# A change to a kernel

A Trainium2 kernel in raw Bass. Each change is traced through the code before it is run; then its result is given, and at the end why.

## The inputs

From the reference program:

~~~python
kernel_name = 'mk_cond_seq_d1_seqx_r4_b30a02'
~~~

The reference program's inputs, by name, type and shape:

~~~text
x: float32 [2, 1024, 256]
cond_1024: float32 [2, 256]
L0_cond_norm1_w: float32 [256]
L0_cond_film1_w: float32 [256, 512]
L0_cond_film1_b: float32 [512]
L0_cond_q_w: float32 [256, 256]
L0_cond_q_b: float32 [256]
L0_cond_k_w: float32 [256, 256]
L0_cond_k_b: float32 [256]
L0_cond_v_w: float32 [256, 256]
L0_cond_v_b: float32 [256]
L0_cond_proj_w: float32 [256, 256]
L0_cond_proj_b: float32 [256]
L0_cond_norm2_w: float32 [256]
L0_cond_film2_w: float32 [256, 512]
L0_cond_film2_b: float32 [512]
L0_cond_mlp_w1: float32 [256, 1024]
L0_cond_mlp_b1: float32 [1024]
L0_cond_mlp_w2: float32 [1024, 256]
L0_cond_mlp_b2: float32 [256]
~~~

## The kernel

This version passes the check below. Parts that the changes do not touch are left out, as marked.

~~~python
from contextlib import ExitStack
import concourse.bass as bass
from concourse import mybir
F32 = mybir.dt.float32
F32R = mybir.dt.float32r
ALU = mybir.AluOpType
ACT = mybir.ActivationFunctionType
AX_X = mybir.AxisListType.X
ds = bass.ds
P = 128
HI, LO = 0, 1
PASSES = [(LO, HI), (HI, LO), (HI, HI)]
EPS = 1e-6
NORM, FB, VB, B1 = (0, 8), (2, 10), 6, 14
NVEC = 22
def film_block_kernel(nc, x, vectors, rows, qk_weights, vp_weights, k_w, film1_wT, film2_wT, out_bias,
                      mlp_w1, mlp_w2, out):
    B, N, D = x.shape
    H = mlp_w1.shape[2]
    DT = D // P
    HT = H // P
    KT = N // P
    TILES = B * KT
    GT = 4
    GW = GT * P
    GROUPS = TILES // GT
    SCALE = float(D) ** -0.5
    LAG = 4
    EARLY = 4
    Q = 32
    QT = P // Q
    VW = D + 2
    assert (B, D, GROUPS, TILES % 2, GW) == (2, 256, 4, 0, 512)
    KW = D + 2
    ctx = ExitStack()
    with ctx:
        def sb(name, shape, dt=F32):
            return ctx.enter_context(nc.sbuf_tensor(name, shape, dt))
        def sem(name):
            return ctx.enter_context(nc.semaphore(name))
        psum = ctx.enter_context(nc.psum_tensor("psum", [P, 8, 512], F32))
        x_rows = sb("x_rows", [P, TILES, D])
        hT = sb("hT", [P, 2, DT, B * N], F32R)
        G_all = sb("G_all", [P, TILES, 2, DT, P], F32R)
        V_all = sb("V_all", [P, TILES, 2, D], F32R)
# ... lines 46 to 51 left out
        keys_first = sb("keys_first", [P, 2, QT, KT, Q])
        crossing = nc.dram_tensor("crossing", [TILES, P, N], F32)
        rows_crossing = nc.dram_tensor("rows_crossing", [GROUPS, P, GT * D], F32)
        xn = sb("xn", [P, GT, D])
        h_full = sb("h_full", [P, DT, GW])
        ident = sb("ident", [P, P])
        vcol = sb("vcol", [P, NVEC])
        add_row = sb("add_row", [P, 2, D])
        coef = sb("coef", [P, 2, B, 2 * DT])
        film_sum = sb("film_sum", [P, 2, B, 2 * DT])
        small = sb("small", [P, 8])
        sumsq = sb("sumsq", [P, 2 * TILES])
        meansq = sb("meansq", [P, 2 * TILES])
# ... lines 65 to 71 left out
        at = [0]
        def weight(width):
            part = raw[:, at[0]:at[0] + DT * width]
            at[0] += DT * width
            return part.rearrange("p (t n) -> p t n", t=DT)
        qk_raw, wvT, wp = weight(D + KW), weight(D), weight(D)
        wqT, wkT = qk_raw[:, :, 0:D], qk_raw[:, :, D:]
        QK_END, VP_END = DT * (D + KW), at[0]
        film_wT = [weight(2 * D).rearrange("p t n -> p (t n)").rearrange("p (k d) -> p k d", d=D) for _ in range(2)]
        cond_rows = [keys_first[:, 0, :, :, :].rearrange("p a k n -> p (a k n)")[:, 0:B * D].rearrange(
            "p (r n) -> p r n", n=D), xn[:, 0:B, :]]
        turned = [turned_even[:, :], raw[:, VP_END:VP_END + N]]
        w1_raw, w2_raw = raw[:, 0:DT * H], raw[:, 0:HT * D]
        turned_rows = raw[:, 0:GT * D]
        columns_first = raw[:, GT * D:2 * GT * D].rearrange("p (a d j n) -> p a d j n", a=QT, d=DT, j=GT)
        flat_probs = probs[:, :, :].rearrange("p a n -> p (a n)")
        bv_wide = flat_probs[:, 0:DT * P].rearrange("p (t n) -> p t n", t=DT)
        wk = flat_probs[:, 256:256 + DT * D].rearrange("p (t n) -> p t n", t=DT)
        bias_rows = flat_probs[:, 768:768 + 2 * D].rearrange("p (r n) -> p r n", n=D)
        gelu_full = flat_probs[:, 0:1024].rearrange("p (a n) -> p a n", a=2)
        gelu = G_all[:, :, :, :, :].rearrange("p t a d n -> p (t a d n)").rearrange(
            "p (m a n) -> p m a n", m=HT, a=2)
# ... lines 94 to 98 left out
        w2_parts = w2[:, :, :, :].rearrange("p t a n -> p a t n")
        def bank(i, w=512):
            return psum[:, i, 0:w]
        vec_in, wvp_in, rows_in, w1_in = map(sem, ("vec_in", "wvp_in", "rows_in", "w1_in"))
        w2_in = [sem(f"w2_in{n}") for n in range(4)]
        wqk_in = [sem(f"wqk_in{e}") for e in range(DT)]
        film_in = [sem("film1_in"), sem("film2_in")]
# ... lines 106 to 110 left out
        half_added = sem("half_added")
        rows_turned, rows_out, columns_in = sem("rows_turned"), sem("rows_out"), sem("columns_in")
        zeroed, ident_ready, ones_ready = sem("zeroed"), sem("ident_ready"), sem("ones_ready")
        k_in, wide_in, film_sums = sem("k_in"), sem("wide_in"), sem("film_sums")
        shift_ready, coef_ready = sem("shift_ready"), sem("coef_ready")
        qk_done, qk_hi, qk_ready = sem("qk_done"), sem("qk_hi"), sem("qk_ready")
        vp_done, vp_hi, vp_ready = sem("vp_done"), sem("vp_hi"), sem("vp_ready")
        bias_ready = sem("bias_ready")
        wide_ready, addrow_done, addrow_ready = sem("wide_ready"), sem("addrow_done"), sem("addrow_ready")
# ... lines 120 to 122 left out
        xT_done, h_done, h_hi, h_ready = sem("xT_done"), sem("h_done"), sem("h_hi"), sem("h_ready")
        G_done, G_hi, G_ready = sem("G_done"), sem("G_hi"), sem("G_ready")
        V_done, V_hi, V_ready = sem("V_done"), sem("V_hi"), sem("V_ready")
# ... lines 126 to 130 left out
        key_terms, bias2_added, bias_scaled = map(sem, ("key_terms", "bias2_added", "bias_scaled"))
# ... lines 132 to 137 left out
        def _(sp):
            def load(dst, src, done):
                sp.dma_start(dst, src).then_inc(done, 16)
            def load_x(g):
                b, t = divmod(g * GT, KT)
                load(x_rows[:, g * GT:(g + 1) * GT, :], x_v[:, b, t:t + GT, :], x_in[g])
            load(x_rows[:, 0:GT // 2, :], x_v[:, 0, 0:GT // 2, :], x_half_in)
            load(x_rows[:, GT // 2:GT, :], x_v[:, 0, GT // 2:GT, :], x_in[0])
            for e in range(DT):
                load(qk_raw[:, e, :], qk_weights[:, e, :], wqk_in[e])
            load(vcol[:, :], vectors, vec_in)
            load(cond_rows[0], rows[0:B, :].partition_broadcast(P), wide_in)
            load(film_wT[0], film1_wT, film_in[0])
            load(raw[:, QK_END:VP_END], vp_weights, wvp_in)
            load_x(1)
            load(wk, k_w, k_in)
            load(bias_rows[:, :, :], rows[B:B + 2, :].partition_broadcast(P), k_in)
            load(add_row[:, :, :], out_bias.partition_broadcast(P), rows_in)
            load_x(2)
            load_x(3)
            load(film_wT[1], film2_wT, film_in[1])
            sp.wait_ge(addrow_done, 1)
            load(w1_raw.rearrange("p (t n) -> p t n", t=DT), mlp_w1, w1_in)
            sp.wait_ge(coef_ready, B)
            sp.wait_ge(xT_done, GROUPS)
            load(cond_rows[1], rows[0:B, :].partition_broadcast(P), wide_in)
            for t in range(TILES):
                if 5 <= t < 9:
                    sp.wait_ge(mlp_ready, t - 4)
                    load(w2_raw[:, (t - 5) * 512:(t - 4) * 512].rearrange("p (t n) -> p t n", n=D),
                         mlp_w2[:, (t - 5) * 2:(t - 4) * 2, :], w2_in[t - 5])
                sp.wait_ge(turned_out[t % 2], 16 * (t // 2 + 1))
                if t >= 2:
                    sp.wait_ge(probsT_ready, t - 1)
                for q in range(QT):
                    sp.dma_start(
# ... lines 174 to 176 left out
            def cross_rows(g):
                sp.wait_ge(rows_turned, g)
                sp.dma_start(rows_crossing[g, :, :], turned_rows).then_inc(rows_out, 16)
                sp.wait_ge(rows_out, 16 * g)
                sp.wait_ge(h_done, DT * (GROUPS + g))
                for q in range(QT):
                    sp.dma_start(
                        columns_first[q * Q:(q + 1) * Q, :, :, :, :].rearrange("p a d j n -> p a (d j n)"),
                        rows_crossing[g, :, q * GT * DT * Q:(q + 1) * GT * DT * Q].rearrange("(a p) n -> p a n", p=Q),
                    ).then_inc(columns_in, 16)
            def store_rows(g):
                b, first = divmod(g * GT, KT)
                for j, end in ((0, 2), (2, 3), (3, 4)) if g == GROUPS - 1 else ((0, 2), (2, 4)):
                    sp.wait_ge(rows_done, TILES + g * GT + end)
                    sp.dma_start(out_v[:, b, first + j:first + end, :],
                                 x_rows[:, g * GT + j:g * GT + end, :]).then_inc(stored, 16)
# ... lines 193 to 196 left out
            for g in range(1, GROUPS):
                store_rows(g)
            sp.wait_ge(stored, 16 * (TILES // 2 + 1))
        @block.gpsimd
        def _(pool):
            pool.memset(ident[:, :], 0.0).then_inc(zeroed, 1)
            pool.memset(power[:, :], -0.5).then_inc(ones_ready, 1)
            pool.wait_ge(zeroed, 1)
            pool.affine_select(out=ident[:, :], in_=ident[:, :], compare_op=ALU.not_equal, fill=1.0,
                               base=0, pattern=[[-1, P]], channel_multiplier=1).then_inc(ident_ready, 1)
            pool.wait_ge(ones_ready, 1)
            def inverse_rms(n):
                cols = ds(n * GT, GT)
                pool.wait_ge(sq_done, n + 1)
                if n < GROUPS:
                    pool.wait_ge(dve_sq_done, n + 1)
                pool.tensor_scalar(meansq[:, cols], sumsq[:, cols], 1.0 / D, EPS, ALU.mult, ALU.add
                                   ).then_inc(mean_done, 1)
                pool.wait_ge(mean_done, n + 1)
                pool.tensor_tensor(rstd[:, cols], meansq[:, cols], power[:, :], ALU.pow).then_inc(rstd_done, 1)
            def high_columns(n, g):
                for d in range(DT):
                    pool.wait_ge(h_done, n * DT + d + 1)
                    pool.tensor_scalar(hT[:, HI, d, g * GW:(g + 1) * GW], h_full[:, d, :], 1.0, 0.0, ALU.mult, ALU.add
                                       ).then_inc(h_hi, 1)
            def normed_rows(n, tiles):
                pool.wait_ge(rstd_done, n + 1)
                for j in tiles:
                    t = n * GT + j
                    pool.tensor_scalar(xn[:, j, :], x_rows[:, t, :], rstd[:, t:t + 1], 0.0, ALU.mult, ALU.add
                                       ).then_inc(xn_done, 1)
            inverse_rms(0)
            normed_rows(0, range(GT // 2, GT))
            pool.wait_ge(vec_in, 16)
            pool.wait_ge(ident_ready, 1)
            for d in range(DT):
                pool.tensor_scalar(bv_wide[:, d, :], ident[:, :], 0.0, vcol[:, VB + d:VB + d + 1], ALU.mult, ALU.add
                                   ).then_inc(wide_ready, 1)
            for g in range(1, GROUPS):
                if g > 2:
                    inverse_rms(g)
                high_columns(g - 1, g - 1)
                if g <= 2:
                    inverse_rms(g)
                pool.wait_ge(xT_done, g)
                normed_rows(g, range(GT if g > 1 else GT - 1))
            high_columns(GROUPS - 1, GROUPS - 1)
            def split_weights(src, dst, chunk, first):
                pool.tensor_scalar(dst[:, HI], src, 1.0, 0.0, ALU.mult, ALU.add).then_inc(mlp_hi, 1)
                pool.wait_ge(mlp_hi, first + chunk + 1)
                pool.tensor_tensor(dst[:, LO], src, dst[:, HI].bitcast(F32), ALU.subtract).then_inc(mlp_ready, 1)
            def split_w1(chunk):
                s = slice(chunk * 512, chunk * 512 + 512)
                split_weights(w1_raw[:, s], w1_flat[:, :, s], chunk, 0)
            def split_w2(chunk):
                tiles = slice(2 * chunk, 2 * chunk + 2)
                split_weights(w2_raw.rearrange("p (t n) -> p t n", n=D)[:, tiles, :], w2_parts[:, :, tiles, :], chunk, 4)
            def second_bias(t):
                row = x_rows[:, ds(t, 1), :].rearrange("p t n -> p (t n)")
                pool.tensor_tensor(row, row, add_row[:, 1, :], ALU.add).then_inc(bias2_added, 1)
            pool.wait_ge(addrow_ready, 1)
            pool.wait_ge(xn_done, TILES)
# ... lines 259 to 286 left out
        def _(act):
            def squares(g, tiles=GT):
                act.wait_ge(x_in[g] if g > 0 else x_half_in, 16)
                for j in range(tiles):
                    t = g * GT + j
                    last = act.activation(V_all[:, t, 0, :], x_rows[:, t, :], ACT.Square,
                                          accum_out=sumsq[:, t:t + 1])
                last.then_inc(sq_done, 1)
            def columns(n, which, b, first=0):
                act.wait_ge(xT_done, n + 1)
                for d in range(DT):
                    act.activation(h_full[:, d, :], bank(first + d), ACT.Identity, bias=coef[:, which, b, DT + d],
                                   scale=coef[:, which, b, d]).then_inc(h_done, 1)
            def high_G(g):
                for d in range(DT):
                    act.wait_ge(G_done, DT * g + d + 1)
                    act.activation(G_all[:, g * GT:(g + 1) * GT, HI, d, :],
                                   bank(2 + d).rearrange("p (t n) -> p t n", t=GT), ACT.Identity,
                                   bias=small[:, d:d + 1]).then_inc(G_hi, 1)
            def high_V(g, tiles=range(GT)):
                for j in tiles:
                    act.wait_ge(V_done, GT * g + j + 1)
                    act.copy(V_all[:, g * GT + j, HI, :], bank(4 + j, D)).then_inc(V_hi, 1)
            squares(0, GT // 2)
            for i in range(DT):
                act.wait_ge(qk_done, i + 1)
                act.activation(qk_w[:, HI, i, :], bank(4 + i, D), ACT.Copy, scale=SCALE).then_inc(qk_hi, 1)
                act.activation(vp_w[:, HI, i, D:VW], bank(4 + i)[:, D:VW], ACT.Copy, scale=SCALE).then_inc(qk_hi, 1)
            act.wait_ge(coef_ready, 1)
            columns(0, 0, slice(0, 1))
            squares(1, GT // 2)
            act.wait_ge(vp_done, 1)
            act.copy(vp_w[:, HI, :, 0:D], bank(6).rearrange("p (t n) -> p t n", t=DT)).then_inc(vp_hi, 1)
            squares(2, GT // 2)
            act.wait_ge(bias_scaled, 1)
            high_G(0)
            for g in range(1, GROUPS):
                act.wait_ge(h_ready, DT * g)
                act.wait_ge(coef_ready, g // 2 + 1)
                columns(g, 0, slice(g // 2, g // 2 + 1))
                high_V(g - 1)
# ... lines 328 to 330 left out
            def exp(t):
                parity = t % 2
                act.wait_ge(exp_bias_ready, t + 1)
                if t >= 2:
                    act.wait_ge(blocks_turned, t - 1)
                act.activation(probs[:, parity, :], psum[:, 2 * parity:2 * parity + 2, :].rearrange("p a n -> p (a n)"),
                               ACT.Exp, bias=exp_bias[:, t:t + 1], scale=1.0,
                               accum_out=row_sum[:, t:t + 1]).then_inc(exp_done, 1)
            def crossed_hi(t):
                act.wait_ge(keys_in[t % 2], 16 * QT * (t // 2 + 1))
                if t == 0:
                    act.wait_ge(V_done, TILES)
                if t >= 2:
                    act.wait_ge(attn_done, t - 1)
                act.copy(probsT[:, t % 2, HI, :, :].rearrange("p k (a n) -> p k a n", n=Q),
                         keys_first[:, t % 2, :, :, :].rearrange("p a k n -> p k a n")).then_inc(probsT_hi, 1)
            def store_turned(t):
                act.wait_ge(blocks_turned, t + 1)
                act.dma_start(crossing[t, :, :], turned[t % 2]).then_inc(turned_out[t % 2], 16)
            def squares_after(g, tiles=range(GT), place=lambda j: xn[:, j, :]):
                act.wait_ge(rows_done, g * GT + GT)
                if g <= 1:
# ... lines 353 to 407 left out
            def mlp(g):
                for m in range(0 if g else EARLY, HT):
                    gelu_tile(g, m, g > 0)
                    if m == 5 and g + 1 < GROUPS:
                        columns_after(g + 1)
                    if m == 6 and g + 2 < GROUPS:
                        squares_after(g + 2)
            for g in range(GROUPS):
                mlp(g)
        @block.vector
        def _(dve):
            def film_products(f, b, place, parts=range(2 * DT)):
                for k in parts:
                    dve.tensor_tensor_reduce(place(b * 2 * DT + k), film_wT[f][:, k, :], cond_rows[f][:, b, :], 1.0, 0.0,
                                             ALU.mult, ALU.add, film_sum[:, f, b, k:k + 1]).then_inc(film_sums, 1)
            def coefficients(f, b):
                n = f * B + b + 1
                dve.wait_ge(film_sums, 2 * DT * n)
                if n == 1:
                    dve.wait_ge(vec_in, 16)
                dve.tensor_tensor(coef[:, f, b, :], film_sum[:, f, b, :], vcol[:, FB[f]:FB[f] + 2 * DT], ALU.add
                                  ).then_inc(shift_ready, 1)
                dve.wait_ge(shift_ready, n)
                dve.scalar_tensor_tensor(out=coef[:, f, b, 0:DT], in0=coef[:, f, b, 0:DT], scalar=1.0,
                                         in1=vcol[:, NORM[f]:NORM[f] + DT], op0=ALU.add, op1=ALU.mult
                                         ).then_inc(coef_ready, 1)
            def normed_rows(n, t, tiles=range(GT)):
                dve.wait_ge(rstd_done, n + 1)
                for j in tiles:
                    dve.tensor_scalar(xn[:, j, :], x_rows[:, ds(t + j, 1), :].rearrange("p t n -> p (t n)"),
                                      rstd[:, ds(n * GT + j, 1)], None, ALU.mult).then_inc(xn_done, 1)
            def turn_rows(g):
                dve.wait_ge(xn_done, TILES + GT * (g + 1))
                dve.wait_ge(mlp_ready, 8)
                if g > 1:
                    dve.wait_ge(rows_out, 16 * (g - 1))
                dve.transpose(turned_rows.rearrange("p (q d j n) -> p d j q n", q=QT, d=DT, j=GT),
                              xn[:, :, :].rearrange("p j (d q n) -> p d j q n", d=DT, q=QT)).then_inc(rows_turned, 1)
            def squares(g):
                dve.wait_ge(x_in[g], 16)
                for t in range(g * GT + GT // 2, (g + 1) * GT):
                    last = dve.tensor_tensor_reduce(V_all[:, t, 0, :], x_rows[:, t, :], x_rows[:, t, :], 1.0, 0.0,
                                                    ALU.mult, ALU.add, sumsq[:, t:t + 1])
                last.then_inc(dve_sq_done, 1)
            def low_columns(n, tokens, parts=range(DT)):
                for d in parts:
                    dve.wait_ge(h_hi, n * DT + (d + 1))
                    dve.tensor_tensor(hT[:, LO, d, tokens], h_full[:, d, :], hT[:, HI, d, tokens].bitcast(F32),
                                      ALU.subtract).then_inc(h_ready, 1)
            def g_place(part):
                return lambda n: G_all[:, n, part, :, :].rearrange("p t n -> p (t n)")
            squares(0)
            normed_rows(0, 0, range(GT // 2))
            dve.wait_ge(wide_in, 16)
            dve.wait_ge(film_in[0], 16)
            film_products(0, 0, g_place(LO))
            coefficients(0, 0)
            for i in range(DT):
                dve.wait_ge(qk_hi, 2 * i + 2)
                for w, cols in ((qk_w[:, :, i, :], slice(0, D)), (vp_w[:, :, i, D:VW], slice(D, VW))):
                    dve.scalar_tensor_tensor(out=w[:, LO, :], in0=bank(4 + i)[:, cols], scalar=SCALE,
                                             in1=w[:, HI, :].bitcast(F32), op0=ALU.mult, op1=ALU.subtract
                                             ).then_inc(qk_ready, 1)
            squares(1)
            low_columns(0, slice(0, GW))
            dve.wait_ge(k_in, 32)
            bq, bk = bias_rows[:, 0, :], bias_rows[:, 1, :]
            for n, (a, b) in enumerate([(wk[:, j, :], bq) for j in range(DT)] + [(bk, bq)]):
                dve.tensor_tensor_reduce(g_place(HI)(n), a, b, 1.0, 0.0,
                                         ALU.mult, ALU.add, small[:, n:n + 1]).then_inc(bias_ready, 1)
            dve.wait_ge(vp_hi, 1)
            dve.tensor_tensor(vp_w[:, LO, :, 0:D], bank(6).rearrange("p (t n) -> p t n", t=DT),
                              vp_w[:, HI, :, 0:D].bitcast(F32), ALU.subtract).then_inc(vp_ready, 1)
            dve.wait_ge(xT_done, 1)
            normed_rows(1, GT, range(GT - 1, GT))
            dve.wait_ge(addrow_done, 1)
            dve.wait_ge(rows_in, 16)
            dve.tensor_tensor(add_row[:, 0, :], bank(7, D), add_row[:, 0, :], ALU.add).then_inc(addrow_ready, 1)
            dve.wait_ge(bias_ready, DT + 1)
            dve.tensor_scalar(small[:, 0:DT + 1], small[:, 0:DT + 1], SCALE, None, ALU.mult).then_inc(bias_scaled, 1)
            dve.wait_ge(bias_scaled, 1)
            def low_G(g):
                for d in range(DT):
                    dve.wait_ge(G_hi, DT * g + d + 1)
                    dve.scalar_tensor_tensor(out=G_all[:, g * GT:(g + 1) * GT, LO, d, :],
                                             in0=bank(2 + d).rearrange("p (t n) -> p t n", t=GT),
                                             scalar=small[:, d:d + 1],
                                             in1=G_all[:, g * GT:(g + 1) * GT, HI, d, :].bitcast(F32),
                                             op0=ALU.add, op1=ALU.subtract).then_inc(G_ready, 1)
            def low_V(g, tiles=range(GT)):
                for j in tiles:
                    t = g * GT + j
                    dve.wait_ge(V_hi, t + 1)
                    dve.tensor_tensor(V_all[:, t, LO, :], bank(4 + j, D), V_all[:, t, HI, :].bitcast(F32),
                                      ALU.subtract).then_inc(V_ready, 1)
            def group_terms(g):
                dve.tensor_scalar(key_term[:, g * GT:(g + 1) * GT], psum[:, 4:8, D:D + 1].rearrange("p a n -> p (a n)"),
                                  small[:, 2:3], None, ALU.add).then_inc(key_terms, 1)
            def late_place(n):
                return V_all[:, TILES - GT + n % GT, LO, :]
            film_products(0, 1, late_place)
            coefficients(0, 1)
            squares(2)
            low_G(0)
            for g in range(1, GROUPS):
                low_columns(g, slice(g * GW, (g + 1) * GW))
                low_V(g - 1)
                group_terms(g - 1)
                if g == 1:
                    squares(3)
                low_G(g)
            def row_maximum(t):
                col, parity = slice(t, t + 1), t % 2
                dve.wait_ge(scores_done, t + 1)
                dve.reduce_max(row_max[:, col], psum[:, 2 * parity:2 * parity + 2, :].rearrange("p a n -> p (a n)"),
                               AX_X, negate=True).then_inc(max_done, 1)
                dve.wait_ge(max_done, t + 1)
                dve.tensor_scalar(exp_bias[:, col], row_max[:, col], key_term[:, col], key_term[:, col],
                                  ALU.subtract, ALU.add).then_inc(exp_bias_ready, 1)
            def turn_blocks(t):
                dve.wait_ge(exp_done, t + 1)
                if t >= 2:
                    dve.wait_ge(turned_out[t % 2], 16 * (t // 2))
                dve.transpose(turned[t % 2].rearrange("p (q k n) -> p k q n", q=QT, k=KT),
                              probs[:, t % 2, :].rearrange("p (k q n) -> p k q n", k=KT, q=QT)
                              ).then_inc(blocks_turned, 1)
            def crossed_lo(t):
                dve.wait_ge(probsT_hi, t + 1)
                hi, lo = (probsT[:, t % 2, part, :, :].rearrange("p k (a n) -> p k a n", n=Q) for part in (HI, LO))
                dve.tensor_tensor(lo, keys_first[:, t % 2, :, :, :].rearrange("p a k n -> p k a n"),
                                  hi.bitcast(F32), ALU.subtract).then_inc(probsT_ready, 1)
            def add_attention(t):
                col = slice(t, t + 1)
                dve.wait_ge(attn_done, t + 1)
                dve.reciprocal(row_inv[:, col], row_sum[:, col]).then_inc(inv_done, 1)
                dve.wait_ge(inv_done, t + 1)
                dve.wait_ge(residual_ready, t + 1)
                dve.scalar_tensor_tensor(out=x_rows[:, t, :], in0=bank(6 + t % 2, D), scalar=row_inv[:, col],
                                         in1=x_rows[:, t, :], op0=ALU.mult, op1=ALU.add).then_inc(rows_done, 1)
            for t in range(TILES):
                if 2 <= t < LAG:
# ... lines 549 to 561 left out
                    turn_blocks(t)
                if t >= LAG:
                    add_attention(t - LAG)
                if LAG <= t < LAG + 2 * DT * B:
                    b, k = divmod(t - LAG, 2 * DT)
                    if t == LAG:
                        dve.wait_ge(film_in[1], 16)
                        dve.wait_ge(wide_in, 32)
                    film_products(1, b, lambda n: h_full[:, 0, 0:D], (k,))
                    if k == 2 * DT - 1:
                        coefficients(1, b)
                if t in (TILES - 5, TILES - 4):
                    normed_rows(GROUPS, 0, range(2) if t == TILES - 5 else range(2, GT))
                if t == TILES - 1:
# ... lines 576 to 582 left out
            def gelu_low(g, m):
                n = g * HT + m
                dve.wait_ge(gelu_done, n * 2 + 2)
                dve.tensor_tensor(gelu[:, m, LO, :], gelu_full[:, m % 2, :], gelu[:, m, HI, :].bitcast(F32),
                                  ALU.subtract).then_inc(gelu_ready, 1)
# ... lines 588 to 596 left out
            def finished_rows(g):
                for j in range(GT):
                    dve.wait_ge(mlp_done, g * GT + (j + 1))
                    dve.wait_ge(bias2_added, g * GT + (j + 1))
                    row = x_rows[:, g * GT + j, :]
                    if g < GROUPS - 1:
                        dve.tensor_tensor(row, bank(4 + j)[:, D:2 * D], row, ALU.add).then_inc(half_added, 1)
                        dve.wait_ge(half_added, g * GT + (j + 1))
                    dve.tensor_tensor(row, bank(4 + j, D), row, ALU.add).then_inc(rows_done, 1)
            def mlp(g):
                for m in range(0 if g else EARLY, HT):
                    gelu_low(g, m)
                    if m == 0 and g + 1 < GROUPS:
                        turn_rows(g + 1)
                    if m == 0:
                        finished_rows(g - 1)
                    if m == 6 and g + 1 < GROUPS:
                        low_columns(g + (GROUPS + 1), slice(g * GW + GW, g * GW + 2 * GW))
                    if m == HT - 1 and g + 2 < GROUPS:
                        normed_rows(g + (GROUPS + 2), g * GT + 2 * GT)
# ... lines 617 to 620 left out
        def _(pe):
            def transpose_rows(n, first=0):
                pe.wait_ge(xn_done, n * GT + GT)
                for d in range(DT):
                    for j in range(GT):
                        last = pe.transpose(bank(first + d)[:, j * P:(j + 1) * P], xn[:, j, d * P:(d + 1) * P], ident[:, :])
                last.then_inc(xT_done, 1)
            def split_matmul(dst, stationary, moving, tiles):
                n = len(tiles) * len(PASSES)
                for a, b in PASSES:
                    for k in tiles:
                        n -= 1
                        last = pe.matmul(dst, stationary(a, k), moving(b, k),
                                         start=(n == len(tiles) * len(PASSES) - 1), stop=(n == 0))
                return last
            def project_g(g):
                if g > 0:
                    pe.wait_ge(G_ready, DT * g)
                s = slice(g * GW, (g + 1) * GW)
                pe.wait_ge(h_hi, DT * (g + 1))
                for j in range(DT):
                    for k in range(DT):
                        pe.matmul(bank(2 + j), qk_w[:, LO, k, j * P:(j + 1) * P], hT[:, HI, k, s],
                                  start=(k == 0), stop=False)
                pe.wait_ge(h_ready, DT * (g + 1))
                for j in range(DT):
                    for part in (LO, HI):
                        for k in range(DT):
                            last = pe.matmul(bank(2 + j), qk_w[:, HI, k, j * P:(j + 1) * P], hT[:, part, k, s],
                                             start=False, stop=(part == HI and k == DT - 1))
                    last.then_inc(G_done, 1)
            def project_v(g, tiles=range(GT)):
                for j in tiles:
                    if g > 0:
                        pe.wait_ge(V_ready, GT * (g - 1) + j + 1)
                        if j == 0:
                            pe.wait_ge(key_terms, g)
                    t = g * GT + j
                    split_matmul(bank(4 + j, VW), lambda a, k: hT[:, a, k, t * P:(t + 1) * P],
                                 lambda b, k: vp_w[:, b, k, :], range(DT)).then_inc(V_done, 1)
            for e in range(DT):
                pe.wait_ge(wqk_in[e], 16)
                for i in range(DT):
                    last = pe.matmul(bank(4 + i, KW), wqT[:, e, i * P:(i + 1) * P], wkT[:, e, :],
                                     start=(e == 0), stop=(e == DT - 1))
                    if e == DT - 1:
                        last.then_inc(qk_done, 1)
            pe.wait_ge(ident_ready, 1)
            transpose_rows(0)
            pe.wait_ge(wvp_in, 16)
            for i in range(DT):
                for e in range(DT):
                    last = pe.matmul(bank(6)[:, i * D:(i + 1) * D], wvT[:, e, i * P:(i + 1) * P], wp[:, e, :],
                                     start=(e == 0), stop=(e == DT - 1))
            last.then_inc(vp_done, 1)
            pe.wait_ge(wide_ready, DT)
            for e in range(DT):
                last = pe.matmul(bank(7, D), bv_wide[:, e, :], wp[:, e, :], start=(e == 0), stop=(e == DT - 1))
            last.then_inc(addrow_done, 1)
            def scores(t):
                if t >= 2:
                    pe.wait_ge(exp_done, t - 1)
                for half in range(2):
                    keys = slice(t // KT * N + half * 512, t // KT * N + half * 512 + 512)
                    last = split_matmul(bank(2 * (t % 2) + half), lambda a, k: G_all[:, t, a, k, :],
                                        lambda s, k: hT[:, s, k, keys], range(DT))
                last.then_inc(scores_done, 1)
            def attention(t):
                pe.wait_ge(probsT_ready, t + 1)
                if t == 0:
                    pe.wait_ge(key_terms, GROUPS)
                    pe.wait_ge(V_ready, TILES)
                if t >= 2:
                    pe.wait_ge(rows_done, t - 1)
                n = 0
                for k in range(KT):
                    for a, s in PASSES:
                        last = pe.matmul(bank(6 + t % 2, D), probsT[:, t % 2, a, k, :], V_all[:, t // KT * KT + k, s, :],
                                         start=(n == 0), stop=(n == KT * len(PASSES) - 1))
                        n += 1
                last.then_inc(attn_done, 1)
            pe.wait_ge(qk_ready, 2 * DT)
            for g in range(GROUPS):
                project_g(g)
                if g + 1 < GROUPS:
                    pe.wait_ge(h_done, DT * (g + 1))
                    transpose_rows(g + 1)
                else:
# ... lines 709 to 719 left out
            project_v(GROUPS - 1, range(2, GT))
            for t in range(3, TILES):
                scores(t)
                if t >= LAG:
                    attention(t - LAG)
                if t == TILES - 3:
                    transpose_rows(GROUPS, 4)
            def hidden(g, m, before=True):
                n = g * HT + m
                if before:
                    pe.wait_ge(gelu_done, n * 2 - 2)
                split_matmul(bank(2 + m % 2), lambda a, k: w1[:, a, k, m * P:(m + 1) * P],
                             lambda b, k: hT[:, b, k, ds(g * GW, GW)], range(DT)).then_inc(hidden_done, 1)
            def project_hidden(g, m, before=True):
                pe.wait_ge(gelu_ready, g * HT + (m + 1))
                for j in range(GT):
# ... lines 736 to 749 left out
                    if m == HT - 1:
                        last.then_inc(mlp_done, 1)
            def mlp(g, before):
                for m in range(HT):
                    if before or m >= EARLY:
                        if m == 0:
                            pe.wait_ge(h_ready, g * DT + DT * (GROUPS + 1))
                        hidden(g, m)
                    if m >= 2:
                        project_hidden(g, m - 2, before)
                    elif before:
                        project_hidden(g - 1, HT - 2 + m)
# ... lines 762 to 776 left out
def laid_out(x, cond_1024, **w):
    import numpy as np
    w = {k.removeprefix("L0_cond_"): np.asarray(v) for k, v in w.items()}
    def by_partition(a):
        return np.ascontiguousarray(a.reshape(-1, P, a.shape[1]).transpose(1, 0, 2))
    def side_by_side(*arrays):
        return np.ascontiguousarray(np.concatenate([by_partition(a).reshape(P, -1) for a in arrays], axis=1))
    wk_bk = np.concatenate([w["k_w"].T, w["k_b"].reshape(-1, 1), w["k_b"].reshape(-1, 1)], axis=1)
    vectors = [w[n] for n in ("norm1_w", "film1_b", "v_b", "norm2_w", "film2_b", "mlp_b1")]
    vectors = np.concatenate([v.reshape(-1, P) for v in vectors], axis=0)
    return {
        "x": np.ascontiguousarray(x),
        "vectors": np.ascontiguousarray(vectors.T),
        "rows": np.concatenate([np.asarray(cond_1024), w["q_b"][None], w["k_b"][None]], axis=0),
        "qk_weights": by_partition(np.concatenate([w["q_w"].T, wk_bk], axis=1)),
        "vp_weights": side_by_side(w["v_w"].T, w["proj_w"]),
        "k_w": by_partition(w["k_w"]),
        "film1_wT": by_partition(w["film1_w"].T),
        "film2_wT": by_partition(w["film2_w"].T),
        "out_bias": np.stack([w["proj_b"], w["mlp_b2"]]),
        "mlp_w1": by_partition(w["mlp_w1"]),
        "mlp_w2": by_partition(w["mlp_w2"]),
    }
def kernel(**inputs):
# ... lines 801 to 805 left out
    for name, a in laid_out(**inputs).items():
        arrays[f"in_{name}_dram"] = a
        args.append(nc.dram_tensor(f"in_{name}_dram", a.shape, _mybir.dt.from_np(a.dtype), kind="ExternalInput").ap())
    shape = arrays["in_x_dram"].shape
    args.append(nc.dram_tensor("out_0_dram", shape, _mybir.dt.float32, kind="ExternalOutput").ap())
# ... lines 811 to 814 left out
~~~

## The check

Each version is built for the chip and then run in the instruction-level simulator with its race detector on. The run must end, and the outputs must be finite and agree with the reference within bounds. A version can fail by a data race, a semaphore race, a deadlock, NaN or inf, wrong values, a read of memory that it has not written, or a refusal by the build. The simulator fills memory that was never written with NaN and refuses most reads of bytes that still belong to an earlier tile. The race detector takes semaphore waits and drains, with what follows from them, as order. Queue order serves between TensorE's matmuls and transposes, except in the row-tile case below; on another engine it does not order a compute instruction's write after an earlier compute instruction's read, whatever the distance. It also counts as data races, when nothing orders them, two engines on one PSUM bank and 32-partition quadrant, reads included; two matmuls from different row tiles of one tiling mode into one bank and quadrant; and two Pool instructions in which different Q7 cores both read or both write the same 16 partitions, the cores being counted from each operand's start partition. A wait on an engine's compute instruction covers its earlier compute instructions. Most reads of SBUF or PSUM bytes last written under another tensor's name are refused, padding included.

## Change 1, to the kernel above

~~~diff
--- before.py
+++ after.py
@@ -12,8 +12,10 @@
 PASSES = [(LO, HI), (HI, LO), (HI, HI)]
 EPS = 1e-6
 NORM, FB, VB, B1 = (0, 8), (2, 10), 6, 14
-NVEC = 22
-def film_block_kernel(nc, x, vectors, rows, qk_weights, vp_weights, k_w, film1_wT, film2_wT, out_bias,
+COND, QB, KB = 22, 26, 28
+NVEC = 30
+FILM_BANK, BIAS_AT = (3, 7), 384
+def film_block_kernel(nc, x, vectors, qk_weights, vp_weights, film1_w, film2_w, out_bias,
                       mlp_w1, mlp_w2, out):
     B, N, D = x.shape
     H = mlp_w1.shape[2]
@@ -27,6 +29,7 @@
     SCALE = float(D) ** -0.5
     LAG = 4
     EARLY = 4
+    WARM = 24
     Q = 32
     QT = P // Q
     VW = D + 2
@@ -58,7 +61,7 @@
         vcol = sb("vcol", [P, NVEC])
         add_row = sb("add_row", [P, 2, D])
         coef = sb("coef", [P, 2, B, 2 * DT])
-        film_sum = sb("film_sum", [P, 2, B, 2 * DT])
+        bias_pair = sb("bias_pair", [P, DT])
         small = sb("small", [P, 8])
         sumsq = sb("sumsq", [P, 2 * TILES])
         meansq = sb("meansq", [P, 2 * TILES])
@@ -77,17 +80,14 @@
         qk_raw, wvT, wp = weight(D + KW), weight(D), weight(D)
         wqT, wkT = qk_raw[:, :, 0:D], qk_raw[:, :, D:]
         QK_END, VP_END = DT * (D + KW), at[0]
-        film_wT = [weight(2 * D).rearrange("p t n -> p (t n)").rearrange("p (k d) -> p k d", d=D) for _ in range(2)]
-        cond_rows = [keys_first[:, 0, :, :, :].rearrange("p a k n -> p (a k n)")[:, 0:B * D].rearrange(
-            "p (r n) -> p r n", n=D), xn[:, 0:B, :]]
+        film_w = [weight(2 * D) for _ in range(2)]
         turned = [turned_even[:, :], raw[:, VP_END:VP_END + N]]
         w1_raw, w2_raw = raw[:, 0:DT * H], raw[:, 0:HT * D]
         turned_rows = raw[:, 0:GT * D]
         columns_first = raw[:, GT * D:2 * GT * D].rearrange("p (a d j n) -> p a d j n", a=QT, d=DT, j=GT)
         flat_probs = probs[:, :, :].rearrange("p a n -> p (a n)")
         bv_wide = flat_probs[:, 0:DT * P].rearrange("p (t n) -> p t n", t=DT)
-        wk = flat_probs[:, 256:256 + DT * D].rearrange("p (t n) -> p t n", t=DT)
-        bias_rows = flat_probs[:, 768:768 + 2 * D].rearrange("p (r n) -> p r n", n=D)
+        ones = flat_probs[:, 256:256 + P]
         gelu_full = flat_probs[:, 0:1024].rearrange("p (a n) -> p a n", a=2)
         gelu = G_all[:, :, :, :, :].rearrange("p t a d n -> p (t a d n)").rearrange(
             "p (m a n) -> p m a n", m=HT, a=2)
@@ -111,7 +111,7 @@
         half_added = sem("half_added")
         rows_turned, rows_out, columns_in = sem("rows_turned"), sem("rows_out"), sem("columns_in")
         zeroed, ident_ready, ones_ready = sem("zeroed"), sem("ident_ready"), sem("ones_ready")
-        k_in, wide_in, film_sums = sem("k_in"), sem("wide_in"), sem("film_sums")
+        ones_set, film_done, bias_paired = sem("ones_set"), sem("film_done"), sem("bias_paired")
         shift_ready, coef_ready = sem("shift_ready"), sem("coef_ready")
         qk_done, qk_hi, qk_ready = sem("qk_done"), sem("qk_hi"), sem("qk_ready")
         vp_done, vp_hi, vp_ready = sem("vp_done"), sem("vp_hi"), sem("vp_ready")
@@ -143,24 +143,18 @@
                 load(x_rows[:, g * GT:(g + 1) * GT, :], x_v[:, b, t:t + GT, :], x_in[g])
             load(x_rows[:, 0:GT // 2, :], x_v[:, 0, 0:GT // 2, :], x_half_in)
             load(x_rows[:, GT // 2:GT, :], x_v[:, 0, GT // 2:GT, :], x_in[0])
+            load(vcol[:, :], vectors, vec_in)
+            load(film_w[0], film1_w, film_in[0])
             for e in range(DT):
                 load(qk_raw[:, e, :], qk_weights[:, e, :], wqk_in[e])
-            load(vcol[:, :], vectors, vec_in)
-            load(cond_rows[0], rows[0:B, :].partition_broadcast(P), wide_in)
-            load(film_wT[0], film1_wT, film_in[0])
+            load_x(1)
             load(raw[:, QK_END:VP_END], vp_weights, wvp_in)
-            load_x(1)
-            load(wk, k_w, k_in)
-            load(bias_rows[:, :, :], rows[B:B + 2, :].partition_broadcast(P), k_in)
+            load_x(2)
             load(add_row[:, :, :], out_bias.partition_broadcast(P), rows_in)
-            load_x(2)
             load_x(3)
-            load(film_wT[1], film2_wT, film_in[1])
+            load(film_w[1], film2_w, film_in[1])
             sp.wait_ge(addrow_done, 1)
             load(w1_raw.rearrange("p (t n) -> p t n", t=DT), mlp_w1, w1_in)
-            sp.wait_ge(coef_ready, B)
-            sp.wait_ge(xT_done, GROUPS)
-            load(cond_rows[1], rows[0:B, :].partition_broadcast(P), wide_in)
             for t in range(TILES):
                 if 5 <= t < 9:
                     sp.wait_ge(mlp_ready, t - 4)
@@ -204,6 +198,7 @@
             pool.wait_ge(zeroed, 1)
             pool.affine_select(out=ident[:, :], in_=ident[:, :], compare_op=ALU.not_equal, fill=1.0,
                                base=0, pattern=[[-1, P]], channel_multiplier=1).then_inc(ident_ready, 1)
+            pool.memset(ones, 1.0).then_inc(ones_set, 1)
             pool.wait_ge(ones_ready, 1)
             def inverse_rms(n):
                 cols = ds(n * GT, GT)
@@ -239,7 +234,7 @@
                 if g <= 2:
                     inverse_rms(g)
                 pool.wait_ge(xT_done, g)
-                normed_rows(g, range(GT if g > 1 else GT - 1))
+                normed_rows(g, range(GT if g > 2 else GT // 2))
             high_columns(GROUPS - 1, GROUPS - 1)
             def split_weights(src, dst, chunk, first):
                 pool.tensor_scalar(dst[:, HI], src, 1.0, 0.0, ALU.mult, ALU.add).then_inc(mlp_hi, 1)
@@ -308,13 +303,13 @@
                     act.wait_ge(V_done, GT * g + j + 1)
                     act.copy(V_all[:, g * GT + j, HI, :], bank(4 + j, D)).then_inc(V_hi, 1)
             squares(0, GT // 2)
+            act.wait_ge(coef_ready, 1)
+            columns(0, 0, slice(0, 1))
             for i in range(DT):
                 act.wait_ge(qk_done, i + 1)
                 act.activation(qk_w[:, HI, i, :], bank(4 + i, D), ACT.Copy, scale=SCALE).then_inc(qk_hi, 1)
                 act.activation(vp_w[:, HI, i, D:VW], bank(4 + i)[:, D:VW], ACT.Copy, scale=SCALE).then_inc(qk_hi, 1)
-            act.wait_ge(coef_ready, 1)
-            columns(0, 0, slice(0, 1))
-            squares(1, GT // 2)
+            squares(1, 1)
             act.wait_ge(vp_done, 1)
             act.copy(vp_w[:, HI, :, 0:D], bank(6).rearrange("p (t n) -> p t n", t=DT)).then_inc(vp_hi, 1)
             squares(2, GT // 2)
@@ -416,16 +411,11 @@
                 mlp(g)
         @block.vector
         def _(dve):
-            def film_products(f, b, place, parts=range(2 * DT)):
-                for k in parts:
-                    dve.tensor_tensor_reduce(place(b * 2 * DT + k), film_wT[f][:, k, :], cond_rows[f][:, b, :], 1.0, 0.0,
-                                             ALU.mult, ALU.add, film_sum[:, f, b, k:k + 1]).then_inc(film_sums, 1)
             def coefficients(f, b):
                 n = f * B + b + 1
-                dve.wait_ge(film_sums, 2 * DT * n)
-                if n == 1:
-                    dve.wait_ge(vec_in, 16)
-                dve.tensor_tensor(coef[:, f, b, :], film_sum[:, f, b, :], vcol[:, FB[f]:FB[f] + 2 * DT], ALU.add
+                dve.wait_ge(film_done, f + 1)
+                sums = bank(FILM_BANK[f], 2 * DT * B).rearrange("p (m r) -> p r m", r=B)
+                dve.tensor_tensor(coef[:, f, b, :], sums[:, b, :], vcol[:, FB[f]:FB[f] + 2 * DT], ALU.add
                                   ).then_inc(shift_ready, 1)
                 dve.wait_ge(shift_ready, n)
                 dve.scalar_tensor_tensor(out=coef[:, f, b, 0:DT], in0=coef[:, f, b, 0:DT], scalar=1.0,
@@ -443,9 +433,9 @@
                     dve.wait_ge(rows_out, 16 * (g - 1))
                 dve.transpose(turned_rows.rearrange("p (q d j n) -> p d j q n", q=QT, d=DT, j=GT),
                               xn[:, :, :].rearrange("p j (d q n) -> p d j q n", d=DT, q=QT)).then_inc(rows_turned, 1)
-            def squares(g):
+            def squares(g, first=GT // 2):
                 dve.wait_ge(x_in[g], 16)
-                for t in range(g * GT + GT // 2, (g + 1) * GT):
+                for t in range(g * GT + first, (g + 1) * GT):
                     last = dve.tensor_tensor_reduce(V_all[:, t, 0, :], x_rows[:, t, :], x_rows[:, t, :], 1.0, 0.0,
                                                     ALU.mult, ALU.add, sumsq[:, t:t + 1])
                 last.then_inc(dve_sq_done, 1)
@@ -454,37 +444,32 @@
                     dve.wait_ge(h_hi, n * DT + (d + 1))
                     dve.tensor_tensor(hT[:, LO, d, tokens], h_full[:, d, :], hT[:, HI, d, tokens].bitcast(F32),
                                       ALU.subtract).then_inc(h_ready, 1)
-            def g_place(part):
-                return lambda n: G_all[:, n, part, :, :].rearrange("p t n -> p (t n)")
             squares(0)
             normed_rows(0, 0, range(GT // 2))
-            dve.wait_ge(wide_in, 16)
-            dve.wait_ge(film_in[0], 16)
-            film_products(0, 0, g_place(LO))
+            dve.wait_ge(vec_in, 16)
+            dve.tensor_tensor(bias_pair[:, :], vcol[:, QB:QB + DT], vcol[:, KB:KB + DT], ALU.mult).then_inc(bias_paired, 1)
             coefficients(0, 0)
+            coefficients(0, 1)
+            squares(1, 1)
             for i in range(DT):
                 dve.wait_ge(qk_hi, 2 * i + 2)
                 for w, cols in ((qk_w[:, :, i, :], slice(0, D)), (vp_w[:, :, i, D:VW], slice(D, VW))):
                     dve.scalar_tensor_tensor(out=w[:, LO, :], in0=bank(4 + i)[:, cols], scalar=SCALE,
                                              in1=w[:, HI, :].bitcast(F32), op0=ALU.mult, op1=ALU.subtract
                                              ).then_inc(qk_ready, 1)
-            squares(1)
             low_columns(0, slice(0, GW))
-            dve.wait_ge(k_in, 32)
-            bq, bk = bias_rows[:, 0, :], bias_rows[:, 1, :]
-            for n, (a, b) in enumerate([(wk[:, j, :], bq) for j in range(DT)] + [(bk, bq)]):
-                dve.tensor_tensor_reduce(g_place(HI)(n), a, b, 1.0, 0.0,
-                                         ALU.mult, ALU.add, small[:, n:n + 1]).then_inc(bias_ready, 1)
+            dve.wait_ge(bias_ready, 1)
+            dve.tensor_scalar(small[:, 0:DT + 1], psum[:, 7, BIAS_AT:BIAS_AT + DT + 1], SCALE, None, ALU.mult
+                              ).then_inc(bias_scaled, 1)
+            dve.wait_ge(xT_done, 1)
+            normed_rows(1, GT, range(GT // 2, GT))
             dve.wait_ge(vp_hi, 1)
             dve.tensor_tensor(vp_w[:, LO, :, 0:D], bank(6).rearrange("p (t n) -> p t n", t=DT),
                               vp_w[:, HI, :, 0:D].bitcast(F32), ALU.subtract).then_inc(vp_ready, 1)
-            dve.wait_ge(xT_done, 1)
-            normed_rows(1, GT, range(GT - 1, GT))
+            squares(2)
             dve.wait_ge(addrow_done, 1)
             dve.wait_ge(rows_in, 16)
             dve.tensor_tensor(add_row[:, 0, :], bank(7, D), add_row[:, 0, :], ALU.add).then_inc(addrow_ready, 1)
-            dve.wait_ge(bias_ready, DT + 1)
-            dve.tensor_scalar(small[:, 0:DT + 1], small[:, 0:DT + 1], SCALE, None, ALU.mult).then_inc(bias_scaled, 1)
             dve.wait_ge(bias_scaled, 1)
             def low_G(g):
                 for d in range(DT):
@@ -503,17 +488,14 @@
             def group_terms(g):
                 dve.tensor_scalar(key_term[:, g * GT:(g + 1) * GT], psum[:, 4:8, D:D + 1].rearrange("p a n -> p (a n)"),
                                   small[:, 2:3], None, ALU.add).then_inc(key_terms, 1)
-            def late_place(n):
-                return V_all[:, TILES - GT + n % GT, LO, :]
-            film_products(0, 1, late_place)
-            coefficients(0, 1)
-            squares(2)
             low_G(0)
             for g in range(1, GROUPS):
                 low_columns(g, slice(g * GW, (g + 1) * GW))
                 low_V(g - 1)
                 group_terms(g - 1)
                 if g == 1:
+                    dve.wait_ge(xT_done, 2)
+                    normed_rows(2, 2 * GT, range(GT // 2, GT))
                     squares(3)
                 low_G(g)
             def row_maximum(t):
@@ -562,13 +544,8 @@
                     turn_blocks(t)
                 if t >= LAG:
                     add_attention(t - LAG)
-                if LAG <= t < LAG + 2 * DT * B:
-                    b, k = divmod(t - LAG, 2 * DT)
-                    if t == LAG:
-                        dve.wait_ge(film_in[1], 16)
-                        dve.wait_ge(wide_in, 32)
-                    film_products(1, b, lambda n: h_full[:, 0, 0:D], (k,))
-                    if k == 2 * DT - 1:
+                if t == LAG:
+                    for b in range(B):
                         coefficients(1, b)
                 if t in (TILES - 5, TILES - 4):
                     normed_rows(GROUPS, 0, range(2) if t == TILES - 5 else range(2, GT))
@@ -658,7 +635,14 @@
                     t = g * GT + j
                     split_matmul(bank(4 + j, VW), lambda a, k: hT[:, a, k, t * P:(t + 1) * P],
                                  lambda b, k: vp_w[:, b, k, :], range(DT)).then_inc(V_done, 1)
-            for e in range(DT):
+            def film(f):
+                pe.wait_ge(film_in[f], 16)
+                for m in range(2 * DT):
+                    for k in range(DT):
+                        last = pe.matmul(bank(FILM_BANK[f])[:, m * B:(m + 1) * B], film_w[f][:, k, m * P:(m + 1) * P],
+                                         vcol[:, COND + k * B:COND + (k + 1) * B], start=(k == 0), stop=(k == DT - 1))
+                last.then_inc(film_done, 1)
+            def query_key(e):
                 pe.wait_ge(wqk_in[e], 16)
                 for i in range(DT):
                     last = pe.matmul(bank(4 + i, KW), wqT[:, e, i * P:(i + 1) * P], wkT[:, e, :],
@@ -666,17 +650,27 @@
                     if e == DT - 1:
                         last.then_inc(qk_done, 1)
             pe.wait_ge(ident_ready, 1)
+            for n in range(WARM):
+                pe.transpose(bank(n % 2)[:, 0:P], ident[:, :], ident[:, :])
+            pe.wait_ge(vec_in, 16)
+            film(0)
+            query_key(0)
             transpose_rows(0)
+            query_key(1)
             pe.wait_ge(wvp_in, 16)
             for i in range(DT):
                 for e in range(DT):
                     last = pe.matmul(bank(6)[:, i * D:(i + 1) * D], wvT[:, e, i * P:(i + 1) * P], wp[:, e, :],
                                      start=(e == 0), stop=(e == DT - 1))
             last.then_inc(vp_done, 1)
-            pe.wait_ge(wide_ready, DT)
-            for e in range(DT):
-                last = pe.matmul(bank(7, D), bv_wide[:, e, :], wp[:, e, :], start=(e == 0), stop=(e == DT - 1))
-            last.then_inc(addrow_done, 1)
+            pe.wait_ge(bias_paired, 1)
+            pe.wait_ge(ones_set, 1)
+            for j in range(DT + 1):
+                for e in range(DT):
+                    kw, qb = ((wkT[:, e, j * P:(j + 1) * P], vcol[:, QB + e:QB + e + 1]) if j < DT else
+                              (ones, bias_pair[:, e:e + 1]))
+                    last = pe.matmul(psum[:, 7, BIAS_AT + j:BIAS_AT + j + 1], kw, qb, start=(e == 0), stop=(e == DT - 1))
+            last.then_inc(bias_ready, 1)
             def scores(t):
                 if t >= 2:
                     pe.wait_ge(exp_done, t - 1)
@@ -702,6 +696,12 @@
             pe.wait_ge(qk_ready, 2 * DT)
             for g in range(GROUPS):
                 project_g(g)
+                if g == 0:
+                    pe.wait_ge(wide_ready, DT)
+                    pe.wait_ge(bias_scaled, 1)
+                    for e in range(DT):
+                        last = pe.matmul(bank(7, D), bv_wide[:, e, :], wp[:, e, :], start=(e == 0), stop=(e == DT - 1))
+                    last.then_inc(addrow_done, 1)
                 if g + 1 < GROUPS:
                     pe.wait_ge(h_done, DT * (g + 1))
                     transpose_rows(g + 1)
@@ -720,6 +720,12 @@
             project_v(GROUPS - 1, range(2, GT))
             for t in range(3, TILES):
                 scores(t)
+                if t == LAG:
+                    pe.wait_ge(key_terms, GROUPS)
+                    pe.wait_ge(V_ready, TILES)
+                    film(1)
+                if t == LAG + 1:
+                    pe.wait_ge(coef_ready, 2 * B)
                 if t >= LAG:
                     attention(t - LAG)
                 if t == TILES - 3:
@@ -783,16 +789,15 @@
         return np.ascontiguousarray(np.concatenate([by_partition(a).reshape(P, -1) for a in arrays], axis=1))
     wk_bk = np.concatenate([w["k_w"].T, w["k_b"].reshape(-1, 1), w["k_b"].reshape(-1, 1)], axis=1)
     vectors = [w[n] for n in ("norm1_w", "film1_b", "v_b", "norm2_w", "film2_b", "mlp_b1")]
-    vectors = np.concatenate([v.reshape(-1, P) for v in vectors], axis=0)
+    cond_by_tile = np.asarray(cond_1024).reshape(2, -1, P).transpose(1, 0, 2)
+    vectors = np.concatenate([v.reshape(-1, P) for v in vectors + [cond_by_tile, w["q_b"], w["k_b"]]], axis=0)
     return {
         "x": np.ascontiguousarray(x),
         "vectors": np.ascontiguousarray(vectors.T),
-        "rows": np.concatenate([np.asarray(cond_1024), w["q_b"][None], w["k_b"][None]], axis=0),
         "qk_weights": by_partition(np.concatenate([w["q_w"].T, wk_bk], axis=1)),
         "vp_weights": side_by_side(w["v_w"].T, w["proj_w"]),
-        "k_w": by_partition(w["k_w"]),
-        "film1_wT": by_partition(w["film1_w"].T),
-        "film2_wT": by_partition(w["film2_w"].T),
+        "film1_w": by_partition(w["film1_w"]),
+        "film2_w": by_partition(w["film2_w"]),
         "out_bias": np.stack([w["proj_b"], w["mlp_b2"]]),
         "mlp_w1": by_partition(w["mlp_w1"]),
         "mlp_w2": by_partition(w["mlp_w2"]),
~~~

### Trace

1. Hunks in order.
- Constants: `COND, QB, KB = 22, 26, 28`, `NVEC = 30`, `FILM_BANK = (3, 7)`, `BIAS_AT = 384`; `rows`, `k_w` dropped.
- `WARM = 24`.
- `film_sum` becomes `bias_pair` [P, 2].
- `film_w` views [P, 2, 512] of `raw`; `ones` at `flat_probs[:, 256:384]`.
- New semaphores `ones_set`, `film_done`, `bias_paired`.
- SP: loads reordered; `wide_in`, `k_in` loads and the `coef_ready`, `xT_done` waits removed.
- Pool: `memset(ones)`.
- Pool: `normed_rows` covers tiles 0, 1 for g = 1, 2.
- ACT: `columns(0)` moves ahead of the qk copies; `squares(1, 1)`.
- DVE: `coefficients` reads banks 3 and 7; `squares` gains `first`.
- DVE: `bias_pair`; `small` read from bank 7; reordering; `normed_rows(1)` and `normed_rows(2)` take tiles 2, 3.
- DVE: `coefficients(1, b)` at t = 4.
- PE: `film`, `query_key`, warm-up transposes into banks 0, 1, bias matmuls into bank 7 columns 384 to 386.
- PE: the addrow matmuls move after `project_g(0)`; `film(1)` at t = 4, a `coef_ready` wait at t = 5.
- Host layouts.

2. Layout. `vectors` rows: 2+4+2+2+4+8 = 22, then cond 4 (index 22 + 2k + b), q_b at 26, k_b at 28, total 30. `film` computes the sum over k of `film_w[:, k, m*P:]`ᵀ times cond columns, landing at column m*B + b, which `"p (m r) -> p r m"` reads back. `wkT[:, e, jP:]` holds k_w transposed by partition, so the bias matmul contracts over the same index e as `wqT`ᵀ·`wkT` does, with q_b tile e as the moving operand. The old `wk` = `by_partition(k_w)` row times bq gave the same sum. `ones`ᵀ·`bias_pair` summed over e is bq·bk on all partitions. Values agree.

3. Accumulation flags. `film` and the bias matmuls finish each group (k = 0, 1) before the next `start`. `query_key(0)` opens banks 4 and 5, `transpose_rows(0)` writes banks 0 and 1, and `query_key(1)` closes 4 and 5. The Trainium skill, PSUM — Partial Sum Buffer, states that a first matmul clears bits only in its own bank, so those open groups survive. All new operands are fp32 SBUF into fp32 PSUM, and each DVE instruction has one PSUM input.

4. Counts. `xn_done`: group 0 gives 2+2, group 1 Pool 0, 1 and DVE 2, 3, group 2 likewise, group 3 Pool 4; `transpose_rows` waits for 4, 8, 12, 16. Writers of group g wait on `xT_done` ≥ g, which follows the wait for 4g, so the counts cannot mix. `sumsq` group 1: ACT t = 4, DVE t = 5 to 7. `sq_done` and `dve_sq_done` still step once per group. `coef_ready` takes 1, 2, then 3, 4, all from DVE.

5. Can the start deadlock? DVE `coefficients(0, 0)` needs `film_done` 1, from PE after `ident_ready`, `vec_in`, `film_in[0]`. ACT `columns(0)` needs `xT_done` 1, which needs `xn_done` 4, given earlier by DVE and Pool. DVE `low_columns(0)` needs Pool `high_columns(0)`, needing `h_done` 2. `bias_ready` needs `bias_paired`, given early. DVE `normed_rows(1)` needs `rstd_done` 2, from `squares(1, 1)` on both engines, which precede it. `addrow_done` needs `h_ready` 2 and `bias_scaled`, both earlier on DVE. `normed_rows(2)` needs `xT_done` 2 and `rstd_done` 3; Pool's `inverse_rms(2)` needs `h_done` 4 from ACT `columns(1)`, after `high_G(0)`, and `squares(2)` on both. No cycle appears here.

6. Bank 3. DVE reads it in `coefficients(0, 0)` and `(0, 1)`. `project_g(0)` rewrites it after `pe.wait_ge(qk_ready, 2 * DT)`, whose increments come later on DVE and cover those reads. ACT first reads bank 3 in `high_G(0)` after `G_done`.

7. Banks 0, 1. Warm-up transposes and `transpose_rows(0)` are PE only, full tiles, in queue order. `transpose_rows(1)` waits on `h_done` 2.

8. Bank 7, early. Bias matmuls write, DVE reads after `bias_ready`, and the addrow matmuls wait on `bias_scaled`. DVE reads `bank(7, D)` after `addrow_done`. The next PE write is `project_v(0)` tile 3, which has no wait of its own for g = 0. The printed loop places `transpose_rows(1)` after `project_g(0)`; the `project_v(0)` call lies in lines 709 to 719, left out. ACT runs `columns(1)`, then `high_V(0)`, then `high_G(1)`. If `project_v(0)` follows `project_g(1)`, `G_ready` 2 from `low_G(0)` covers the DVE add. If it follows `transpose_rows(1)` directly, the printed cover is `xn_done` 8, whose DVE increments come from `normed_rows(1)`, now ahead of the `add_row` add. The old order also had `normed_rows(1)` ahead of that add, and the `vp_ready` read of bank 6 ahead of `normed_rows(1)`. Its position cannot be fixed from the printed lines, so this stays open.

9. Bank 6. The DVE read of `bank(6)` now follows `normed_rows(1)`. `project_v(0)` reads `vp_w[:, LO]` and must be ordered after DVE's write of it, which a wait on `vp_ready` gives; that wait is not printed. It covers the bank 6 read, but not the `add_row` read that follows `squares(2)`.

10. `raw` reuse. `w1_raw` spans columns 0 to 2048, over `wqT`, `wkT` (0 to 1028), `wvT` and `wp` (to 2052). Its load waits on `addrow_done`, and every PE read of these, bias matmuls included, precedes that increment. `film_w[0]` spans 2052 to 3076 and is reused as `turned[1]`, written by DVE after `film_done` 1 was waited on. `film_w[1]`, 3076 to 4100, overlaps none of the printed aliases; `columns_first` ends at 2048.

11. `ones` and `bv_wide` lie in `probs[:, 0]`. `exp(0)` overwrites them after `exp_bias_ready`, which follows `scores_done` 1, later on PE than both reads. The Pool memset has one operand at partition 0 and disjoint bytes from its neighbours. `bias_pair` is written once before its read.

12. `film(1)` in bank 7 at t = 4. Earlier readers: ACT `high_V(3)`, DVE `low_V(3)`, `group_terms(3)`; the waits `V_ready` 16 (which follows `V_hi` 16) and `key_terms` 4 cover them, and `attention(0)` carried the same waits at this point, so no new stall arises. DVE at t = 4 runs `add_attention(0)` on bank 6, needing `attention(0)`, issued right after `film(1)`, then reads bank 7. `attention(1)` writes bank 7 at t = 5 after `coef_ready` 4. DVE reaches that point needing `scores_done` up to about t + 1; `scores(5)` is issued before the wait and needs `exp_done` 4. Lines 549 to 561 are left out; a need for `scores(6)` at DVE's t = 4 is not shown. `transpose_rows(GROUPS, 4)` uses banks 4, 5.

13. Removed waits. SP's `coef_ready` and `xT_done` guarded only the `xn` load, now gone. The crossing loads into `keys_first` still wait on `turned_out`. The removed junk writes into `G_all`, `V_all`, `h_full` remove hazards only. New `squares(1, 1)` junk writes hit distinct `V_all` tiles per engine. `coef[:, 1]` is now complete earlier; its reader `columns_after` is left out. ACT reads `coef[:, 0, 1]` after `coef_ready` 2.

14. Weighing. No printed line shows a fault. The `film(1)` access to bank 7 is closed by `pe.wait_ge(V_ready, TILES)`, `key_terms` and `pe.wait_ge(coef_ready, 2 * B)`. The riskiest access is the late DVE read of `bank(7, D)` against `project_v(0)` tile 3, whose order is set in unprinted lines; `pe.wait_ge(G_ready, DT * g)` closes it if `project_g(1)` comes first. The forecast is a pass, with a bank 7 race as the remaining risk.

Verdict before the run: it passes the check (chance of passing: 62 in 100).

### Result

The version passed the check.

## Why change 1 passed

A near version failed with a data race:

~~~text
PsumBankConflict: PSUM bank conflict (core 0): PE WRITE(psum) and the earlier DVE READ(psum) both use PSUM bank 7, partitions 0-31, and nothing orders them: the earlier instruction is DVE instruction #10 and engine PE is only synchronized with DVE instructions through #7.
Prior Instruction I-794 : DVE TensorTensor wait:S[film_done]>=1 out=[dt.float32@coef_set+4:[[16, 128], [1, 4]]] in=[dt.float32@psum_set+3905:[[4096, 128], [2, 4]], dt.float32@vcol_set+2:[[30, 128], [1, 4]]] op=AluOpType.add  update:S[shift_ready]++1
[cut]
~~~

From that version to this one (the hunks that bear on the fault; 3 others are left out):

~~~diff
--- before.py
+++ after.py
@@ -15,5 +15,5 @@
 COND, QB, KB = 22, 26, 28
 NVEC = 30
-FILM_AT, BIAS_AT = (320, 328), 384
+FILM_BANK, BIAS_AT = (3, 7), 384
 def film_block_kernel(nc, x, vectors, qk_weights, vp_weights, film1_w, film2_w, out_bias,
                       mlp_w1, mlp_w2, out):
@@ -415,5 +415,5 @@
                 n = f * B + b + 1
                 dve.wait_ge(film_done, f + 1)
-                sums = psum[:, 7, FILM_AT[f]:FILM_AT[f] + 2 * DT * B].rearrange("p (m r) -> p r m", r=B)
+                sums = bank(FILM_BANK[f], 2 * DT * B).rearrange("p (m r) -> p r m", r=B)
                 dve.tensor_tensor(coef[:, f, b, :], sums[:, b, :], vcol[:, FB[f]:FB[f] + 2 * DT], ALU.add
                                   ).then_inc(shift_ready, 1)
@@ -638,7 +639,6 @@
                 pe.wait_ge(film_in[f], 16)
                 for m in range(2 * DT):
-                    at = FILM_AT[f] + m * B
                     for k in range(DT):
-                        last = pe.matmul(psum[:, 7, at:at + B], film_w[f][:, k, m * P:(m + 1) * P],
+                        last = pe.matmul(bank(FILM_BANK[f])[:, m * B:(m + 1) * B], film_w[f][:, k, m * P:(m + 1) * P],
                                          vcol[:, COND + k * B:COND + (k + 1) * B], start=(k == 0), stop=(k == DT - 1))
                 last.then_inc(film_done, 1)
~~~

The easiest place to break was PSUM bank 7, which now holds the bias sums, the addrow result and the second film sums. The rule comes from the check and from the Trainium skill, PSUM — Partial Sum Buffer: two engines on one bank and 32-partition quadrant collide even at disjoint columns.

The near version kept the first film sums in bank 7 at `FILM_AT` 320. I-794 waits on `film_done` ≥ 1, writes `coef_set+4` and reads `psum_set+3905` = 7·512 + 321 with step 2: the add of `coefficients(0, 1)`. The message does not name the PE write. It is likely the bias matmul at `BIAS_AT`, whose only DVE wait is `pe.wait_ge(bias_paired, 1)`, an increment issued before both `coefficients` calls.

`FILM_BANK = (3, 7)` moves those sums to bank 3. Its next printed writer, `project_g(0)`, stands behind `pe.wait_ge(qk_ready, 2 * DT)`, incremented later on DVE than both reads. Apart from the `add_row` read, whose order before `project_v(0)` is set in left-out lines, the bank 7 handovers to the new or moved TensorE writes and to `attention(1)` are ordered by `pe.wait_ge(bias_scaled, 1)`, `pe.wait_ge(key_terms, GROUPS)`, `pe.wait_ge(V_ready, TILES)` and `pe.wait_ge(coef_ready, 2 * B)`; removing them singly was not run. The skill page reports wrong reads and status 1004 when such accesses overlap; the simulator pass settles nothing about the chip.

The trace in hindsight. One clause of step 3 is overstated: the `bias_pair` product and the second instruction of `coefficients` have no PSUM input, so what holds is at most one. Step 6 decided the risk that the near version ran into: `pe.wait_ge(qk_ready, 2 * DT)` covers the DVE reads of bank 3. Steps 8 and 12 closed the other bank 7 handovers, except the `add_row` read that step 8 left open, with `bias_scaled`, `V_ready` 16, `key_terms` 4 and `coef_ready` 4. Steps 8, 9, 12 and 13 rested on left-out lines: the place of `project_v(0)`, the `vp_ready` wait, the start of DVE's tile loop, `columns_after`. The pass settles, for the checker, that the `add_row` read of `bank(7, D)` is ordered before `project_v(0)` tile 3 and that the wait at t = 5 does not deadlock; the ordering line for `project_v(0)` is not printed.

To carry over. When a change parks a small matmul result in spare columns of a PSUM bank, list every later TensorE write to that bank, at any columns, and find a wait on an increment that the reading engine makes on a compute instruction or a drain at or after its last read.
